# A change to a kernel

A Trainium2 kernel in raw Bass. Each change is traced through the code before it is run; then its result is given, and at the end why.

## The inputs

From the reference program:

~~~python
kernel_name = 'mk_gnn_ffn_d1_gnn_r8_944a0f'
~~~

The reference program's inputs, by name, type and shape:

~~~text
x: float32 [1250, 512]
src: int32 [40000]
dst: int32 [40000]
L0_gnn_W1: float32 [512, 256]
L0_gnn_b1: float32 [256]
L0_gnn_W2: float32 [256, 512]
L0_gnn_b2: float32 [512]
L0_ffn_W_gate: float32 [512, 8]
L0_ffn_b_gate: float32 [8]
L0_ffn_W_thr: float32 [512, 1]
L0_ffn_b_thr: float32 [1]
L0_ffn_W_exp: float32 [8, 512, 512]
L0_ffn_b_exp: float32 [8, 512]
~~~

## The kernel

This version passes the check below. Parts that the changes do not touch are left out, as marked.

~~~python
from contextlib import ExitStack
import concourse.bass as bass
from concourse import mybir
ALU = mybir.AluOpType
ACT = mybir.ActivationFunctionType
AX_X = mybir.AxisListType.X
F32 = mybir.dt.float32
F16 = mybir.dt.float16
I32 = mybir.dt.int32
I16 = mybir.dt.int16
ds = bass.ds
LN_EPS = 1e-5
MAX_THRESHOLD = 0.25
WSCALE = 64.0
def gnn_moe(nc, x, src, dst, W1, b1, W2, b2, Wg, bg, Wt, bt, We, be, out):
    N, D = x.shape
    C = W1.shape[1]
    NE = src.shape[0]
    EXP = We.shape[0]
    TILES = 10
    R = N // TILES
    KD = D // 128
    KC = C // 128
    EP = 125
# ... lines 25 to 28 left out
    HI = 5
    LO = 250
    SW = HI * LO
    WPT = 5
    NW = TILES * WPT
    PART = 4
# ... lines 35 to 41 left out
    SEG = 128
    SEGS = 3
    REC = 2 * SEGS
    HOT = SEGS * SEG
# ... lines 46 to 48 left out
    BANK = 512
# ... lines 50 to 53 left out
    with ExitStack() as ctx:
        def sb(name, shape, dt=F32):
            return ctx.enter_context(nc.sbuf_tensor(name, shape, dt))
        def sem(name):
            return ctx.enter_context(nc.semaphore(name))
        ps_g = ctx.enter_context(nc.psum_tensor("ps_g", [128, 5 * BANK], F32))
        ps_w = [ctx.enter_context(nc.psum_tensor(f"ps_w{i}", [128, BANK], F32)) for i in range(2)]
        ps_a = ctx.enter_context(nc.psum_tensor("ps_a", [128, BANK], F32))
        g_view = ps_g[:, 0:KC * SW].rearrange("p (c s) -> p c s", c=KC)
        RING = 4
        ps_exp = [ps_g[0:R, i * BANK:(i + 1) * BANK] for i in range(RING)]
        ps_gate = ps_g[0:R, RING * BANK:RING * BANK + TILES * 2 * G1].rearrange("p (t g) -> p t g", t=TILES)
        ps_t = [ps_a, ps_w[1]]
        ps_y = [ps_w[0][0:R, :]] + ps_exp
        YS = len(ps_y)
# ... lines 69 to 81 stand in the diff
        step_inv = sb("step_inv", [NW, 1])
        first_end = sb("first_end", [NW, 1])
        step_half = sb("step_half", [NW, 1])
# ... lines 85 to 89 left out
        x_sb = sb("x_sb", [R, TILES, D])
        w1_sb = sb("w1_sb", [128, KD, C])
        b1_all = sb("b1_all", [R, C])
        std_diag = [sb(f"std_diag{i}", [R, R]) for i in range(2)]
        w2_sb = sb("w2_sb", [128, KC, D])
        b2_sb = sb("b2_sb", [R, D])
# ... lines 96 to 103 stand in the diff
        early = sb("early", [128, KC * SW])
        hi_a, hi_f, lo_f, pos_f = (early[0:ROWS, k * EP * GJ:(k + 1) * EP * GJ].rearrange("p (j e) -> p j e", j=GJ)
# ... lines 106 to 121 left out
        HOTS = 8
        split = sb("split", [128, HOTS * PART * HOT], F16)
        hot = [split[0:EP, b * PART * HOT:(b + 1) * PART * HOT].rearrange("p (c h) -> p c h", c=PART) for b in range(HOTS)]
        stats1 = sb("stats1", [R, TILES, 6])
        mv1 = sb("mv1", [R, TILES, 2])
        std1 = sb("std1", [R, TILES])
# ... lines 128 to 143 stand in the diff
        rstd2 = sb("rstd2", [R, TILES])
        shift2 = sb("shift2", [R, TILES])
# ... lines 146 to 151 stand in the diff
        lg_c = sb("lg_c", [R, TILES, EXP])
        ex = sb("ex", [R, TILES, EXP])
        ex_sum = sb("ex_sum", [R, TILES])
        ex_rec = sb("ex_rec", [R, TILES])
        te = sb("te", [R, TILES])
# ... lines 157 to 164 left out
        weight = sb("weight", [R, TILES, EXP])
        weight_s = sb("weight_s", [R, EXP, TILES])
# ... lines 167 to 170 left out
        wg_in, bg_in, be_in = sem("wg_in"), sem("bg_in"), sem("be_in")
        we_in = [sem(f"we_in{i}") for i in range(2)]
# ... lines 173 to 182 left out
        r_done, r_ready = sem("r_done"), sem("r_ready")
# ... lines 184 to 187 left out
        win_done, win_out = sem("win_done"), sem("win_out")
        win_moved = [sem(f"win_moved{q}") for q in range(WPT)]
        a_summed = sem("a_summed")
        g_done = sem("g_done")
        we_hi_done, we_lo_done = sem("we_hi_done"), sem("we_lo_done")
        wg_hi_done, wg_lo_done = sem("wg_hi_done"), sem("wg_lo_done")
        deg_done, deg_ready = sem("deg_done"), sem("deg_ready")
        g_out, y_done, xb_ready, x1_ready = sem("g_out"), sem("y_done"), sem("xb_ready"), sem("x1_ready")
        ln2_stats, ln2_mv, ln2_std, ln2_rstd = sem("ln2_stats"), sem("ln2_mv"), sem("ln2_std"), sem("ln2_rstd")
        ln2_shift = sem("ln2_shift")
        xn2_ready, xn2_turned, xhi_ready, xlo_ready = sem("xn2_ready"), sem("xn2_turned"), sem("xhi_ready"), sem("xlo_ready")
        gate_done, gate_step, exps_ready = sem("gate_done"), sem("gate_step"), sem("exps_ready")
        logits_ready = sem("logits_ready")
# ... lines 201 to 206 stand in the diff
        NORM_AT = {0: 2, 1: 4, 2: 5, 3: 6}
        STD_AT = {0: 0, 2: 1, 3: 2, 4: 3, 5: 4}
        RSTD_AT = {1: 0, 3: 1, 4: 2, 5: 3, 6: 4}
        LAST_SLOT = {2: 0, 4: 1, 5: 2, 6: 3, 7: 4, 8: 5, 9: 6}
        turn_bank = [ps_g[:, (3 + k) * BANK:(4 + k) * BANK] for k in range(2)]
# ... lines 212 to 217 stand in the diff
        def fixed_of(w):
            return next(n for end, n in FIXED if w < end)
# ... lines 220 to 223 left out
        def freed_by(w):
            return w - 2 if w < EARLY + 2 else w - 3 if w < EARLY + 4 else w - 4
# ... lines 226 to 237 stand in the diff
            sp.dma_start(dst_i[:, :, :], dst.rearrange("(g j e) -> g j e", j=GJ, e=EP)).then_inc(dst_in, 16)
            sp.dma_start(src_i[:, :, :], src.rearrange("(g j e) -> g j e", j=GJ, e=EP)).then_inc(src_in, 16)
            for j in range(TILES // 2):
                if j == 1:
                    sp.dma_start(w1_sb[:, :, :], W1.rearrange("(k p) c -> p k c", p=128)).then_inc(w1_in, 16)
                sp.dma_start(x_sb[0:112, 2 * j:2 * j + 2, :],
                             x[2 * j * R:(2 * j + 2) * R, :].rearrange("(t p) d -> p t d", p=R)[0:112, :, :]).then_inc(x_in[j], 16)
            sp.dma_start(b1_all[:, :], b1.partition_broadcast(R)).then_inc(b1_in, 16)
            def load_expert(e):
                sp.dma_start(stage[e % 2][:, :].rearrange("p (k f) -> p k f", k=KD),
                             We[e, :, :].rearrange("(k p) f -> p k f", p=128)).then_inc(we_in[e % 2], 16)
# ... lines 249 to 253 left out
            sp.dma_start(bg_sb[:, 0:EXP], bg.partition_broadcast(R)).then_inc(bg_in, 16)
            sp.dma_start(bg_sb[:, EXP:G1], bt.partition_broadcast(R)).then_inc(bg_in, 16)
            load_expert(0)
            load_expert(1)
            for w in range(NW):
                i, q = w // WPT, w % WPT
                sp.wait_ge(win_out, w + 1)
                if q == 0 and i >= 3:
                    sp.wait_ge(g_done, i - 2)
# ... lines 263 to 277 stand in the diff
            nc.gpsimd.memset(ident[:, :], 0.0).then_inc(const_base, 1)
            nc.gpsimd.memset(ones[:, :], 1.0).then_inc(const_ready, 1)
# ... lines 280 to 315 left out
            pool.wait_ge(self_base, 2)
            nc.gpsimd.affine_select(out=self_pos[0:WIN, :], in_=self_pos[0:WIN, :], compare_op=ALU.not_equal, fill=1.0,
# ... lines 318 to 323 stand in the diff
                act.dma_start(x_sb[112:R, a:z, :], x.rearrange("(t p) d -> p t d", p=R)[112:R, a:z, :]).then_inc(x_rest[k], 16)
            act.wait_ge(const_ready, 2)
            nc.scalar.activation(std1[:, 0:1], eps[0:R, :], ACT.Sqrt).then_inc(ln1_warm, 1)
            act.wait_ge(lo_ready, 5)
            def low_places(q):
                nc.scalar.activation(places[q][:, :, SEG:HOT], iota_lo[:, :].unsqueeze(1).broadcast_to([EP, PART, 2 * SEG]),
                                     ACT.Copy).then_inc(lo_ready, 1)
            def positions(w):
                nc.scalar.activation(places[w % WPT][:, :, 0:SEG], iota_pos[:, :, :], ACT.Identity,
                                     bias=win_base[:, w:w + 1], scale=1.0).then_inc(pos_ready, 1)
            def deviations(j):
                act.wait_ge(ln1_mv, 2 * j + 2)
                nc.scalar.activation(std1[:, 2 * j:2 * j + 2], mv1[:, 2 * j:2 * j + 2, 1], ACT.Sqrt, bias=eps[0:R, :],
                                     scale=1.0).then_inc(ln1_std, 1)
# ... lines 338 to 383 left out
            for k in range(SLOTS):
# ... lines 385 to 389 left out
                if k + XTS < TILES:
                    turned(k + XTS)
                if k in LAST_SLOT:
                    block_out(LAST_SLOT[k])
            rectified(TILES - 1)
            for w in range(max(LAST_SLOT.values()) + 1, NW):
# ... lines 396 to 405 stand in the diff
            def deviation(i):
                act.wait_ge(ln2_mv, i + 1)
                nc.scalar.activation(std2[:, i:i + 1], mv2[:, i, 1:2], ACT.Sqrt, bias=eps[0:R, :], scale=1.0).then_inc(ln2_std, 1)
            def norm(i):
                act.wait_ge(ln2_shift, i + 1)
                if i >= 2:
                    act.wait_ge(xn2_turned, i - 1)
                nc.scalar.activation(xn[i % 2][:, :], x_sb[:, i, :], ACT.Identity, bias=shift2[:, i:i + 1],
# ... lines 414 to 443 stand in the diff
            nc.vector.tensor_reduce(cmin[:, :], dst_i[:, :, :], AX_X, ALU.min).then_inc(prep, 1)
            nc.vector.tensor_reduce(cmax[:, :], dst_i[:, :, :], AX_X, ALU.max).then_inc(prep, 1)
            dve.wait_ge(const_ready, CONSTS)
            dve.wait_ge(prep, 2)
            nc.vector.tensor_tensor(above[:, :, :], last_row[:, :].unsqueeze(1).broadcast_to([ROWS, GJ, NW]),
                                    cmin[:, :].unsqueeze(2).broadcast_to([ROWS, GJ, NW]), ALU.is_ge).then_inc(prep, 1)
            nc.vector.tensor_tensor(below[:, :, :], base_row[:, :].unsqueeze(1).broadcast_to([ROWS, GJ, NW]),
                                    cmax[:, :].unsqueeze(2).broadcast_to([ROWS, GJ, NW]), ALU.is_le).then_inc(prep, 1)
# ... lines 452 to 559 left out
            def column_sum(i):
# ... lines 561 to 563 left out
                nc.vector.tensor_tensor(a_sum, a_t[0] if i == 1 else a_sum, a_t[i % 3], ALU.add).then_inc(a_summed, 1)
            for w in range(NW):
# ... lines 566 to 568 left out
                if w >= 3 * WPT + 1 and (w - 1) % WPT == 0:
                    column_sum((w - 1) // WPT - 2)
            column_sum(TILES - 2)
# ... lines 572 to 583 stand in the diff
            dve.wait_ge(b2_in, 16)
            dve.wait_ge(bg_in, 32)
            for i in range(TILES):
                nc.vector.scalar_tensor_tensor(out=x_sb[:, i, :], in0=b2_sb[:, :], scalar=deg1[:, i:i + 1], in1=x_sb[:, i, :],
                                               op0=ALU.mult, op1=ALU.add).then_inc(xb_ready, 1)
            def turn_over(i):
                if i < TILES:
                    dve.wait_ge(xb_ready, i + 1)
                    dve.wait_ge(y_done, i + 1)
                    nc.vector.tensor_tensor(x_sb[:, i, :], ps_y[i % YS], x_sb[:, i, :], ALU.add).then_inc(x1_ready, 1)
                if 1 <= i <= TILES:
                    dve.wait_ge(ln2_std, i)
                    nc.vector.reciprocal(rstd2[:, i - 1:i], std2[:, i - 1:i]).then_inc(ln2_rstd, 1)
                if i < TILES:
                    dve.wait_ge(x1_ready, i + 1)
                    nc.vector.bn_stats(stats2[:, i, :], x_sb[:, i, :]).then_inc(ln2_stats, 1)
                if 1 <= i <= TILES:
                    dve.wait_ge(ln2_rstd, i)
                    nc.vector.scalar_tensor_tensor(out=shift2[:, i - 1:i], in0=mv2[:, i - 1, 0:1], scalar=-1.0, in1=rstd2[:, i - 1:i],
                                                   op0=ALU.mult, op1=ALU.mult).then_inc(ln2_shift, 1)
                if i < TILES:
                    dve.wait_ge(ln2_stats, i + 1)
# ... lines 606 to 613 stand in the diff
                s[0] = s[0] + 1
                dve.wait_ge(gate_step, s[0])
            def per_tile(col):
                return col[:, :].unsqueeze(2).broadcast_to([R, TILES, EXP])
            def gate_weights():
# ... lines 619 to 641 left out
                step(nc.vector.scalar_tensor_tensor(out=wnone[:, :], in0=wsum[:, :], scalar=0.0, in1=wsum[:, :],
                                                    op0=ALU.is_equal, op1=ALU.add))
                step(nc.vector.reciprocal(wrec[:, :], wnone[:, :]))
                nc.vector.tensor_tensor(weight[:, :, :], picked[:, :, :], per_tile(wrec), ALU.mult).then_inc(weight_ready, 1)
                dve.wait_ge(weight_ready, 1)
# ... lines 647 to 689 stand in the diff
            pe.wait_ge(hits_ready, 2)
            for a in range(2):
                for j in range(GJ):
                    turned = nc.tensor.transpose(ps_g[0:NW, a * BANK + j * ROWS:a * BANK + (j + 1) * ROWS], hit_idx[:, a, j, :],
                                                 ident[0:ROWS, 0:ROWS])
# ... lines 695 to 763 left out
            def count(w):
# ... lines 765 to 771 left out
                def one_step():
                    turn = pe.snap(turn_reg)
                    for p, n in enumerate(parts_of(w)):
                        pe.wait_ge(hot_ready[p], turn)
                        for c in range(n):
                            mm = nc.tensor.matmul(bank[:, 0:LO], hot[hot_at(w, p)][:, c, 0:SEG], hot[hot_at(w, p)][:, c, SEG:SEG + LO],
# ... lines 778 to 786 left out
            for w in range(NW):
                count(w)
                if w < WPT + LAG:
                    nc.tensor.matmul(ps_w[w % 2][:, 0:2], zeros[0:1, 0:128], zeros[0:1, 0:2], start=False, stop=True,
                                     skip_group_check=True).then_inc(win_done, 1)
# ... lines 792 to 804 left out
            def y_tile(i):
                pe.wait_ge(g_out, 1 + sum(i >= z for a, z in G_PARTS))
                if i >= YS:
                    pe.wait_ge(x1_ready, i - YS + 1)
                elif i >= 1:
                    pe.wait_ge(g_out, len(G_PARTS))
                for c in range(KC):
                    y = nc.tensor.matmul(ps_y[i % YS], g_sb[:, c, tokens[i]], w2_sb[:, c, :], start=(c == 0), stop=(c == KC - 1))
                y.then_inc(y_done, 1)
# ... lines 814 to 820 stand in the diff
                    t = nc.tensor.transpose(ps_t[i % 2][:, k * 128:k * 128 + R], xn[i % 2][:, k * 128:(k + 1) * 128], ident[0:R, 0:R])
                t.then_inc(xn2_turned, 1)
            def gate(i):
                pe.wait_ge(xlo_ready, i + 1)
                if i == 0:
                    pe.wait_ge(wg_lo_done, 1)
                    pe.wait_ge(g_out, len(G_PARTS))
                for k in range(KD):
                    nc.tensor.matmul(ps_gate[:, i, :], xhi[:, k, tokens[i]], wg_2[:, k, :], start=(k == 0), stop=False,
                                     skip_group_check=True)
                for k in range(KD):
# ... lines 832 to 884 stand in the diff
def kernel(**inputs):
    import numpy as _np
# ... lines 887 to 902 left out
~~~

## The check

Each version is built for the chip and then run in the instruction-level simulator with its race detector on. The run must end, and the outputs must be finite and agree with the reference within bounds. A version can fail by a data race, a semaphore race, a deadlock, NaN or inf, wrong values, a read of memory that it has not written, or a refusal by the build. The simulator fills memory that was never written with NaN and refuses most reads of bytes that still belong to an earlier tile. The race detector takes semaphore waits and drains, with what follows from them, as order. Queue order serves between TensorE's matmuls and transposes, except in the row-tile case below; on another engine it does not order a compute instruction's write after an earlier compute instruction's read, whatever the distance. It also counts as data races, when nothing orders them, two engines on one PSUM bank and 32-partition quadrant, reads included; two matmuls from different row tiles of one tiling mode into one bank and quadrant; and two Pool instructions in which different Q7 cores both read or both write the same 16 partitions, the cores being counted from each operand's start partition. A wait on an engine's compute instruction covers its earlier compute instructions. Most reads of SBUF or PSUM bytes last written under another tensor's name are refused, padding included.

## Change 1, to the kernel above

~~~diff
--- before.py
+++ after.py
@@ -69,13 +69,25 @@
         ps_first = ps_exp + [ps_w[0][0:R, :], ps_a[0:R, :], ps_w[1][0:R, :]]
         FIRST_AT = (0, 1, 2, 3, 4, 5, 6, 0, 1, 4)
         FILL_AT = TILES - RING
+        PAIRS = TILES // 2
+        UNITS = PAIRS * (EXP - 1)
+        H = D // 2
+        ps_y4 = [ps_g[:, 4 * BANK:5 * BANK], ps_g[:, 3 * BANK:4 * BANK], ps_a[:, :], ps_w[1][:, :]]
+        ps_x3 = [ps_g[:, 2 * BANK:3 * BANK], ps_g[:, 0:BANK], ps_g[:, BANK:2 * BANK]]
+        Y_AFTER = (1, 4, 6, 7)
+        X_AFTER = (3, 8, 9)
+        ps_spare = ps_w[0]
+        BLOCKS = 7
+        B11, B21, B22, T1, T2, T3, T4 = range(BLOCKS)
+        S1, S2, S3, S4 = range(4)
         ident = sb("ident", [128, 128])
         self_pos = sb("self_pos", [128, SEG + HI - 1], F16)
         self_lo = sb("self_lo", [128, 2 * LO - WIN], F16)
         iota_pos = sb("iota_pos", [EP, PART, SEG], I16)
         iota_lo = sb("iota_lo", [EP, 2 * SEG], I16)
         win_base = sb("win_base", [EP, NW])
-        places = [sb(f"places{q}", [EP, PART, HOT], I16) for q in range(WPT)]
+        places_all = sb("places", [128, WPT * PART * HOT], I16)
+        places = [places_all[0:EP, q * PART * HOT:(q + 1) * PART * HOT].rearrange("p (c h) -> p c h", c=PART) for q in range(WPT)]
         base_row = sb("base_row", [ROWS, NW])
         last_row = sb("last_row", [ROWS, NW])
         step_col = sb("step_col", [NW, 1])
@@ -96,8 +108,11 @@
         wg_sb = sb("wg_sb", [128, KD, G1])
         bg_sb = sb("bg_sb", [R, G1])
         stage = [sb(f"stage{i}", [128, KD * D]) for i in range(2)]
-        we_hi = [sb(f"we_hi{i}", [128, KD * D], F16) for i in range(2)]
-        we_lo = [sb(f"we_lo{i}", [128, KD * D], F16) for i in range(2)]
+        wb_hi = [sb(f"wb_hi{i}", [128, BLOCKS, 2, H], F16) for i in range(2)]
+        wb_lo = [sb(f"wb_lo{i}", [128, BLOCKS, 2, H], F16) for i in range(2)]
+        we_hi = wb_hi[0][:, :, :, :].rearrange("p q k f -> p (q k f)")[:, 0:KD * D]
+        we_lo = wb_lo[0][:, :, :, :].rearrange("p q k f -> p (q k f)")[:, 0:KD * D]
+        t_sum = sb("t_sum", [128, 4, 2, H])
         wg_2 = sb("wg_2", [128, KD, 2 * G1], F16)
         src_i = sb("src_i", [ROWS, GJ, EP], I32)
         dst_i = sb("dst_i", [ROWS, GJ, EP], I32)
@@ -128,16 +143,32 @@
         rstd1 = sb("rstd1", [R, TILES])
         xn = [sb(f"xn{i}", [R, D]) for i in range(2)]
         XTS = 4
-        x_t = [sb(f"x_t{i}", [128, KD, R]) for i in range(XTS)]
-        r_sb = sb("r_sb", [R, TILES, C])
+        x_t_all = sb("x_t", [128, 2 * 4 * 2 * 128])
+        x_t = [x_t_all[:, i * KD * R:(i + 1) * KD * R].rearrange("p (k t) -> p k t", k=KD) for i in range(XTS)]
+        r_all = sb("r_sb", [128, TILES * C])
+        r_sb = r_all[0:R, :].rearrange("p (t c) -> p t c", t=TILES)
         counts = [sb(f"counts{i}", [SEG, LO]) for i in range(WPT)]
-        late = sb("late", [R, 4 * SW])
-        a_t = [late[:, i * SW:(i + 1) * SW] for i in range(3)]
-        a_sum = late[:, 3 * SW:4 * SW]
-        assert EXP * D <= 4 * SW
-        be_sb = late[:, 0:EXP * D].rearrange("p (e f) -> p e f", e=EXP)
+        late = sb("late", [128, 4 * SW])
+        a_t = [late[0:R, i * SW:(i + 1) * SW] for i in range(3)]
+        a_sum = late[0:R, 3 * SW:4 * SW]
+        assert KD * N <= 4 * SW
+        xt = late[:, 0:KD * N].rearrange("p (k n) -> p k n", k=KD)
         deg1 = sb("deg1", [R, TILES])
         g_sb = early[:, :].rearrange("p (c s) -> p c s", c=KC)
+        KB = 3 * EXP
+        be_in3 = early[0:KB, 0:D]
+        be_hi = early[0:KB, D:D + D // 2].bitcast(F16)
+        be_3 = early[:, D + D // 2:2 * D].bitcast(F16)
+        w_t = early[:, 2 * D:2 * D + N // 2].bitcast(F16)
+        w_3 = sb("w_3", [R, TILES, KB])
+        w_hi = sb("w_hi", [R, TILES, EXP], F16)
+        be_mask = sb("be_mask", [KB, 1])
+        W_GROUPS = ((0, 4), (4, 8), (8, TILES))
+        s_hi = places_all[:, 0:PAIRS * 4 * 2 * 128].bitcast(F16).rearrange("p (j c k t) -> p j c k t", j=PAIRS, c=4, k=2)
+        s_lo = r_all[:, 0:PAIRS * 4 * 128].bitcast(F16).rearrange("p (j c k t) -> p j c k t", j=PAIRS, c=4, k=2)
+        S_SLOTS = 3
+        s_sum = [flat.rearrange("p (c k t) -> p c k t", c=4, k=2) for flat in
+                 (x_t_all[:, 0:1024], x_t_all[:, 1024:2048], places_all[:, PAIRS * 1024:PAIRS * 1024 + 2048].bitcast(F32))]
         stats2 = sb("stats2", [R, TILES, 6])
         mv2 = sb("mv2", [R, TILES, 2])
         std2 = sb("std2", [R, TILES])
@@ -146,6 +177,7 @@
         assert 2 * KD * N <= HOTS * PART * HOT
         xhi = split[:, 0:KD * N].rearrange("p (k n) -> p k n", k=KD)
         xlo = split[:, KD * N:2 * KD * N].rearrange("p (k n) -> p k n", k=KD)
+        assert 2 * KD * N + 128 <= HOTS * PART * HOT
         lg_a = sb("lg_a", [R, TILES, G1])
         lg_b = sb("lg_b", [R, TILES, G1])
         lg_max = sb("lg_max", [R, TILES])
@@ -201,6 +233,13 @@
         weight_ready = sem("weight_ready")
         exp_done, acc_step = sem("exp_done"), sem("acc_step")
         bias_added, out_sent = sem("bias_added"), sem("out_sent")
+        xt_ready, s_pads, s_added, s_hi_done, s_lo_done = (sem("xt_ready"), sem("s_pads"), sem("s_added"), sem("s_hi_done"),
+                                                           sem("s_lo_done"))
+        t_added, wb_hi_done, wb_lo_done = sem("t_added"), sem("wb_hi_done"), sem("wb_lo_done")
+        product_done = sem("product_done")
+        mask_ready, be_hi_done, be_ready, bias_zeroed = sem("mask_ready"), sem("be_hi_done"), sem("be_ready"), sem("bias_zeroed")
+        w_hi_done, w_3_ready, w_turned, w_t_ready, bias_done = (sem("w_hi_done"), sem("w_3_ready"), sem("w_turned"),
+                                                                sem("w_t_ready"), sem("bias_done"))
         ln1_warm = sem("ln1_warm")
         CONSTS = 7
         SLOTS = TILES
@@ -212,6 +251,7 @@
         r_bank = [ps_g[0:R, (1 + k) * BANK:(1 + k) * BANK + C] for k in range(2)]
         mean_bank = ps_g[:, 2 * BANK:2 * BANK + C]
         G_PARTS = ((0, 1), (1, 5), (5, TILES))
+        SUMS_AT = {9: 0, 10: 1, 11: 2}
         tokens = [slice(i * R, (i + 1) * R) for i in range(TILES)]
         def parts_of(w):
             return next(parts for end, parts in STEPS if w < end)
@@ -226,12 +266,16 @@
         def moved(eng, tile):
             for q in range(WPT):
                 eng.wait_ge(win_moved[q], 16 * (tile + 1))
-        def expert_loop(eng, first, body, last):
-            first()
-            with eng.Fori(0, EXP // 2 - 1) as ii:
-                body(2 * ii + 1, 1, ii)
-                body(2 * ii + 2, 0, ii)
-            last(EXP - 1, 1)
+        PRODUCT, READ = {}, {}
+        for t in range(UNITS + 1):
+            for name, u in (("P1", t), ("P7", t - 1), ("P2", t), ("P3", t - 1), ("P6", t), ("P4", t - 1), ("P5", t)):
+                if 0 <= u < UNITS:
+                    PRODUCT[name, u] = len(PRODUCT) + 1
+            for name, u in (("P1", t), ("P7", t - 1), ("P3", t - 1), ("P6", t), ("P4", t - 1), ("P5", t)):
+                if 0 <= u < UNITS:
+                    READ[name, u] = TILES + len(READ) + 1
+        def expert_of(u):
+            return 1 + u // PAIRS
         block = ctx.enter_context(nc.Block())
         @block.sync
         def _(sp):
@@ -263,15 +307,18 @@
                     sp.wait_ge(a_summed, max(i - 3, 1))
                 sp.dma_start(a_t[i % 3][q * WIN:(q + 1) * WIN, :].rearrange("p (h l) -> p h l", h=HI),
                              counts[q][0:WIN * HI, :]).then_inc(win_moved[q], 16)
-            sp.wait_ge(g_done, TILES)
-            sp.wait_ge(deg_done, 1)
-            sp.dma_start(be_sb, be.rearrange("e f -> (e f)").partition_broadcast(R).rearrange("p (e f) -> p e f", e=EXP)).then_inc(be_in, 16)
-            for e in range(2, EXP):
-                sp.wait_ge(we_lo_done, e - 1)
+            sp.wait_ge(we_lo_done, 1)
+            load_expert(2)
+            sp.wait_ge(y_done, TILES)
+            for r in range(3):
+                sp.dma_start(be_in3[r * EXP:(r + 1) * EXP, :], be[:, :]).then_inc(be_in, 16)
+            for e in range(3, EXP):
+                sp.wait_ge(wb_lo_done, BLOCKS * (e - 2))
                 load_expert(e)
-            for i in range(TILES):
-                sp.wait_ge(acc_step, TILES * (EXP - 1) + i + 1 + RING)
-                sp.dma_start(out[i * R:i * R + 112, :], x_sb[0:112, i, :]).then_inc(out_sent, 16)
+            for u in range(UNITS - PAIRS, UNITS):
+                for name, i in (("P3", 2 * (u % PAIRS)), ("P4", 2 * (u % PAIRS) + 1)):
+                    sp.wait_ge(acc_step, READ[name, u])
+                    sp.dma_start(out[i * R:i * R + 112, :], x_sb[0:112, i, :]).then_inc(out_sent, 16)
             sp.wait_ge(out_sent, 32 * TILES)
         @block.gpsimd
         def _(pool):
@@ -318,6 +365,44 @@
                                     base=-(HI - 1), pattern=[[1, SEG + HI - 1]], channel_multiplier=-HI).then_inc(self_ready, 1)
             nc.gpsimd.affine_select(out=self_lo[0:WIN, :], in_=self_lo[0:WIN, :], compare_op=ALU.not_equal, fill=1.0,
                                     base=-(LO - WIN), pattern=[[1, 2 * LO - WIN]], channel_multiplier=-1).then_inc(self_ready, 1)
+            def block_sums(e):
+                w = stage[e % 2][:, :].rearrange("p (k f) -> p k f", k=KD)
+                b11, b12, b21, b22 = w[:, 0:2, 0:H], w[:, 0:2, H:D], w[:, 2:4, 0:H], w[:, 2:4, H:D]
+                pool.wait_ge(we_in[e % 2], 16 * (e // 2 + 1))
+                if e > 1:
+                    pool.wait_ge(wb_lo_done, BLOCKS * (e - 1))
+                nc.gpsimd.tensor_tensor(t_sum[:, T1 - T1, :, :], b12, b11, ALU.subtract).then_inc(t_added, 1)
+                nc.gpsimd.tensor_tensor(t_sum[:, T3 - T1, :, :], b22, b12, ALU.subtract).then_inc(t_added, 1)
+                pool.wait_ge(t_added, 4 * (e - 1) + 1)
+                nc.gpsimd.tensor_tensor(t_sum[:, T2 - T1, :, :], b22, t_sum[:, T1 - T1, :, :], ALU.subtract).then_inc(t_added, 1)
+                pool.wait_ge(t_added, 4 * (e - 1) + 3)
+                nc.gpsimd.tensor_tensor(t_sum[:, T4 - T1, :, :], b21, t_sum[:, T2 - T1, :, :], ALU.subtract).then_inc(t_added, 1)
+            def token_sums(j):
+                total = s_sum[j % S_SLOTS]
+                a1, a2 = xt[:, 0:2, tokens[2 * j]], xt[:, 2:4, tokens[2 * j]]
+                b1, b2 = xt[:, 0:2, tokens[2 * j + 1]], xt[:, 2:4, tokens[2 * j + 1]]
+                pool.wait_ge(xt_ready, 2 * j + 2)
+                if j >= S_SLOTS:
+                    pool.wait_ge(s_lo_done, j - S_SLOTS + 1)
+                nc.gpsimd.tensor_tensor(total[:, S1, :, 0:R], b1, b2, ALU.add).then_inc(s_added, 1)
+                nc.gpsimd.tensor_tensor(total[:, S3, :, 0:R], a1, b1, ALU.subtract).then_inc(s_added, 1)
+                pool.wait_ge(s_added, 4 * j + 1)
+                nc.gpsimd.tensor_tensor(total[:, S2, :, 0:R], total[:, S1, :, 0:R], a1, ALU.subtract).then_inc(s_added, 1)
+                pool.wait_ge(s_added, 4 * j + 3)
+                nc.gpsimd.tensor_tensor(total[:, S4, :, 0:R], a2, total[:, S2, :, 0:R], ALU.subtract).then_inc(s_added, 1)
+            pool.wait_ge(win_out, NW)
+            nc.gpsimd.memset(split[:, 2 * KD * N:2 * KD * N + 4], 0.0).then_inc(s_pads, 1)
+            block_sums(1)
+            pool.wait_ge(r_done, TILES)
+            for total in s_sum:
+                nc.gpsimd.memset(total[:, :, :, R:128], 0.0).then_inc(s_pads, 1)
+            for j in range(PAIRS):
+                token_sums(j)
+            pool.wait_ge(y_done, TILES)
+            nc.gpsimd.memset(be_3[:, :], 0.0).then_inc(bias_zeroed, 1)
+            nc.gpsimd.memset(w_t[:, :], 0.0).then_inc(bias_zeroed, 1)
+            for e in range(2, EXP):
+                block_sums(e)
         @block.scalar
         def _(act):
             def load_rest(k, a, z):
@@ -396,10 +481,24 @@
                 block_out(w)
                 if w == 30:
                     act.wait_ge(we_in[0], 16)
-                    nc.scalar.activation(we_hi[0][:, :], stage[0][:, :], ACT.Copy, scale=WSCALE).then_inc(we_hi_done, 1)
+                    nc.scalar.activation(we_hi, stage[0][:, :], ACT.Copy, scale=WSCALE).then_inc(we_hi_done, 1)
                 if w == 32:
                     act.wait_ge(wg_in, 32)
                     nc.scalar.activation(wg_2[:, :, 0:G1], wg_sb[:, :, :], ACT.Copy, scale=WSCALE).then_inc(wg_hi_done, 1)
+            def high_blocks(e):
+                w = stage[e % 2][:, :].rearrange("p (k f) -> p k f", k=KD)
+                hi = wb_hi[e % 2]
+                act.wait_ge(we_in[e % 2], 16 * (e // 2 + 1))
+                if e == 2:
+                    act.wait_ge(exp_done, TILES)
+                if e > 2:
+                    act.wait_ge(product_done, PRODUCT["P4", PAIRS * (e - 2) - 1])
+                nc.scalar.activation(hi[:, B11, :, :], w[:, 0:2, 0:H], ACT.Copy, scale=WSCALE).then_inc(wb_hi_done, 1)
+                nc.scalar.activation(hi[:, B21:B22 + 1, :, :].rearrange("p q k f -> p k q f"),
+                                     w[:, 2:4, :].rearrange("p k (q f) -> p k q f", q=2), ACT.Copy, scale=WSCALE).then_inc(wb_hi_done, 1)
+                act.wait_ge(t_added, 4 * e)
+                nc.scalar.activation(hi[:, T1:T4 + 1, :, :], t_sum[:, :, :, :], ACT.Copy, scale=WSCALE).then_inc(wb_hi_done, 1)
+            high_blocks(1)
             act.wait_ge(g_done, TILES)
             for a, z in G_PARTS:
                 nc.scalar.activation(g_sb[:, :, a * R:z * R], g_view[:, :, a * R:z * R], ACT.Copy).then_inc(g_out, 1)
@@ -414,30 +513,45 @@
                                      scale=rstd2[:, i:i + 1]).then_inc(xn2_ready, 1)
             def turn(i):
                 act.wait_ge(xn2_turned, i + 1)
-                nc.scalar.activation(xhi[:, :, tokens[i]], ps_t[i % 2][:, :].rearrange("p (k t) -> p k t", k=KD)[:, :, 0:R],
-                                     ACT.Copy).then_inc(xhi_ready, 1)
-            def high_part(e, par, m):
-                act.wait_ge(we_in[1 - par], 16 * (m + 2))
-                act.wait_ge(exp_done, TILES * e)
-                nc.scalar.activation(we_hi[1 - par][:, :], stage[1 - par][:, :], ACT.Copy, scale=WSCALE).then_inc(we_hi_done, 1)
-            def first_pass():
-                for i in range(TILES + 2):
-                    if i >= 2:
-                        turn(i - 2)
-                    if 1 <= i <= TILES:
-                        norm(i - 1)
-                    if i < TILES:
-                        deviation(i)
-                act.wait_ge(we_in[1], 16)
-                nc.scalar.activation(we_hi[1][:, :], stage[1][:, :], ACT.Copy, scale=WSCALE).then_inc(we_hi_done, 1)
-                act.wait_ge(logits_ready, 1)
-                nc.scalar.activation(ex[:, :, :], lg_c[:, :, :], ACT.Exp).then_inc(exps_ready, 1)
-                nc.scalar.activation(te[:, :], lg_a[:, :, EXP], ACT.Exp, scale=-1.0).then_inc(exps_ready, 1)
-            def last_pass(e, par):
-                for i in range(TILES):
-                    act.wait_ge(acc_step, TILES * e + i + 1 + RING)
+                turned_x = ps_t[i % 2][:, :].rearrange("p (k t) -> p k t", k=KD)[:, :, 0:R]
+                nc.scalar.activation(xt[:, :, tokens[i]], turned_x, ACT.Copy).then_inc(xt_ready, 1)
+                nc.scalar.activation(xhi[:, :, tokens[i]], turned_x, ACT.Copy).then_inc(xhi_ready, 1)
+            def high_sums(j):
+                act.wait_ge(s_pads, 1 + S_SLOTS)
+                act.wait_ge(s_added, 4 * (j + 1))
+                nc.scalar.activation(s_hi[:, j, :, :, :], s_sum[j % S_SLOTS], ACT.Copy).then_inc(s_hi_done, 1)
+            for i in range(TILES + 2):
+                if i >= 2:
+                    turn(i - 2)
+                if 1 <= i <= TILES:
+                    norm(i - 1)
+                if i < TILES:
+                    deviation(i)
+                if i in SUMS_AT:
+                    high_sums(SUMS_AT[i])
+            act.wait_ge(logits_ready, 1)
+            nc.scalar.activation(ex[:, :, :], lg_c[:, :, :], ACT.Exp).then_inc(exps_ready, 1)
+            nc.scalar.activation(te[:, :], lg_a[:, :, EXP], ACT.Exp, scale=-1.0).then_inc(exps_ready, 1)
+            for j in range(len(SUMS_AT), PAIRS):
+                high_sums(j)
+            act.wait_ge(weight_ready, 1)
+            nc.scalar.activation(w_hi[:, :, :], weight[:, :, :], ACT.Copy).then_inc(w_hi_done, 1)
+            act.wait_ge(w_hi_done, 1)
+            nc.scalar.activation(w_3[:, :, 0:2 * EXP].rearrange("p t (r e) -> p t r e", r=2),
+                                 w_hi[:, :, :].unsqueeze(2).broadcast_to([R, TILES, 2, EXP]), ACT.Copy).then_inc(w_3_ready, 1)
+            high_blocks(2)
+            act.wait_ge(be_in, 48)
+            nc.scalar.activation(be_hi, be_in3, ACT.Copy).then_inc(be_hi_done, 1)
+            act.wait_ge(bias_zeroed, 2)
+            for g, (a, z) in enumerate(W_GROUPS):
+                act.wait_ge(w_turned, g + 1)
+                nc.scalar.activation(w_t[0:KB, a * R:z * R], ps_spare[0:KB, 0:(z - a) * R], ACT.Copy).then_inc(w_t_ready, 1)
+            for e in range(3, EXP):
+                high_blocks(e)
+            for u in range(UNITS - PAIRS, UNITS):
+                for name, i in (("P3", 2 * (u % PAIRS)), ("P4", 2 * (u % PAIRS) + 1)):
+                    act.wait_ge(acc_step, READ[name, u])
                     act.dma_start(out[i * R + 112:(i + 1) * R, :], x_sb[112:R, i, :]).then_inc(out_sent, 16)
-            expert_loop(act, first_pass, high_part, last_pass)
         @block.vector
         def _(dve):
             dve.wait_ge(dst_in, 16)
@@ -572,12 +686,22 @@
             dve.wait_ge(wg_hi_done, 1)
             nc.vector.scalar_tensor_tensor(out=wg_2[:, :, G1:2 * G1], in0=wg_sb[:, :, :], scalar=WSCALE,
                                            in1=wg_2[:, :, 0:G1], op0=ALU.mult, op1=ALU.subtract).then_inc(wg_lo_done, 1)
-            def low_weights(e, par):
-                dve.wait_ge(we_hi_done, e + 1)
-                nc.vector.scalar_tensor_tensor(out=we_lo[par][:, :], in0=stage[par][:, :], scalar=WSCALE, in1=we_hi[par][:, :],
-                                               op0=ALU.mult, op1=ALU.subtract).then_inc(we_lo_done, 1)
-            low_weights(0, 0)
+            dve.wait_ge(we_hi_done, 1)
+            nc.vector.scalar_tensor_tensor(out=we_lo, in0=stage[0][:, :], scalar=WSCALE, in1=we_hi,
+                                           op0=ALU.mult, op1=ALU.subtract).then_inc(we_lo_done, 1)
+            def low_block(e, q):
+                w = stage[e % 2][:, :].rearrange("p (k f) -> p k f", k=KD)
+                of = {B11: w[:, 0:2, 0:H], B21: w[:, 2:4, 0:H], B22: w[:, 2:4, H:D]}
+                dve.wait_ge(wb_hi_done, 3 * (e - 1) + (1 if q == B11 else 2 if q <= B22 else 3))
+                nc.vector.scalar_tensor_tensor(out=wb_lo[e % 2][:, q, :, :], in0=of[q] if q <= B22 else t_sum[:, q - T1, :, :],
+                                               scalar=WSCALE, in1=wb_hi[e % 2][:, q, :, :],
+                                               op0=ALU.mult, op1=ALU.subtract).then_inc(wb_lo_done, 1)
+            for q in (B11, B21, B22):
+                low_block(1, q)
             column_sum(TILES - 1)
+            for q in (T1, T2, T3, T4):
+                low_block(1, q)
+            nc.vector.tensor_reduce(be_mask[:, :], ident[0:KB, EXP:2 * EXP], AX_X, ALU.add).then_inc(mask_ready, 1)
             dve.wait_ge(deg_done, 1)
             nc.vector.tensor_copy(deg1[:, :], ps_a[0:R, 0:TILES]).then_inc(deg_ready, 1)
             dve.wait_ge(deg_ready, 1)
@@ -606,8 +730,13 @@
                     nc.vector.bn_aggr(mv2[:, i, :], stats2[:, i, :]).then_inc(ln2_mv, 1)
                 if i >= 2:
                     dve.wait_ge(xhi_ready, i - 1)
-                    nc.vector.tensor_tensor(xlo[:, :, tokens[i - 2]], ps_t[i % 2][:, :].rearrange("p (k t) -> p k t", k=KD)[:, :, 0:R],
+                    dve.wait_ge(xt_ready, i - 1)
+                    nc.vector.tensor_tensor(xlo[:, :, tokens[i - 2]], xt[:, :, tokens[i - 2]],
                                             xhi[:, :, tokens[i - 2]], ALU.subtract).then_inc(xlo_ready, 1)
+            def low_sums(j):
+                dve.wait_ge(s_hi_done, j + 1)
+                nc.vector.tensor_tensor(s_lo[:, j, :, :, :], s_sum[j % S_SLOTS], s_hi[:, j, :, :, :],
+                                        ALU.subtract).then_inc(s_lo_done, 1)
             s = [0]
             def step(ins):
                 ins.then_inc(gate_step, 1)
@@ -647,43 +776,71 @@
                 nc.vector.tensor_scalar(weight_s[:, :, :].rearrange("p e t -> p t e"), weight[:, :, :], 1.0 / WSCALE, None,
                                         ALU.mult).then_inc(weight_ready, 1)
                 dve.wait_ge(weight_ready, 2)
-            def add_expert(e, par, i):
-                dve.wait_ge(exp_done, TILES * e + i + 1)
-                if not isinstance(e, int) or 0 < e < EXP - 1:
-                    dve.wait_ge(bias_added, TILES * (e - 1) + i + 1)
-                first = isinstance(e, int) and e == 0
-                nc.vector.scalar_tensor_tensor(out=x_sb[:, i, :], in0=ps_first[FIRST_AT[i]] if first else ps_exp[(TILES * par + i) % RING],
-                                               scalar=weight_s[:, ds(e, 1), i], in1=x_sb[:, i, :],
+            def add_first(i):
+                dve.wait_ge(exp_done, i + 1)
+                nc.vector.scalar_tensor_tensor(out=x_sb[:, i, :], in0=ps_first[FIRST_AT[i]], scalar=weight_s[:, 0, i:i + 1],
+                                               in1=x_sb[:, i, :], op0=ALU.mult, op1=ALU.add).then_inc(acc_step, 1)
+            def add_bias(i):
+                dve.wait_ge(bias_done, i + 1)
+                nc.vector.tensor_tensor(x_sb[:, i, :], ps_spare[0:R, :], x_sb[:, i, :], ALU.add).then_inc(bias_added, 1)
+            def add_product(name, u, bank, i, a, z, at):
+                dve.wait_ge(product_done, PRODUCT[name, u])
+                dve.wait_ge(acc_step, READ[name, u] - 2)
+                nc.vector.scalar_tensor_tensor(out=x_sb[:, i, a:z], in0=bank[0:R, at:at + z - a],
+                                               scalar=weight_s[:, expert_of(u), i:i + 1], in1=x_sb[:, i, a:z],
                                                op0=ALU.mult, op1=ALU.add).then_inc(acc_step, 1)
-            def add_bias(e, i):
-                nc.vector.scalar_tensor_tensor(out=x_sb[:, i, :], in0=be_sb[:, ds(e, 1), :], scalar=weight[:, i, ds(e, 1)],
-                                               in1=x_sb[:, i, :], op0=ALU.mult, op1=ALU.add).then_inc(bias_added, 1)
-            def first_pass():
-                for i in range(TILES + 2):
-                    turn_over(i)
-                gate_weights()
-                for i in range(TILES):
-                    add_expert(0, 0, i)
-                    if i == 0:
-                        dve.wait_ge(be_in, 16)
-                    dve.wait_ge(acc_step, i + 1 + RING)
-                    add_bias(0, i)
-                    if i == 4:
-                        low_weights(1, 1)
-            def one_pass(e, par, m):
-                for i in range(TILES):
-                    add_expert(e, par, i)
-                    dve.wait_ge(acc_step, TILES * e + i + 1 + RING)
-                    add_bias(e, i)
-                    if i == 4:
-                        low_weights(e + 1, 1 - par)
-            def last_pass(e, par):
-                for i in range(TILES):
-                    dve.wait_ge(bias_added, TILES * (e - 1) + i + 1)
-                    add_bias(e, i)
-                    dve.wait_ge(bias_added, TILES * e + i + 1)
-                    add_expert(e, par, i)
-            expert_loop(dve, first_pass, one_pass, last_pass)
+            for i in range(TILES + 2):
+                turn_over(i)
+                if i in SUMS_AT:
+                    low_sums(SUMS_AT[i])
+            gate_weights()
+            for i in range(TILES):
+                add_first(i)
+                if i == 2:
+                    dve.wait_ge(w_hi_done, 1)
+                    nc.vector.tensor_tensor(w_3[:, :, 2 * EXP:KB], weight[:, :, :], w_hi[:, :, :], ALU.subtract).then_inc(w_3_ready, 1)
+                if i in (5, 7):
+                    low_sums(len(SUMS_AT) + (i - 5) // 2)
+            for u in range(UNITS + 1):
+                e, j = expert_of(u), u % PAIRS
+                left, right = 2 * j, 2 * j + 1
+                was_left, was_right = 2 * ((u - 1) % PAIRS), 2 * ((u - 1) % PAIRS) + 1
+                y, x = ps_y4[u % 4], ps_x3[u % 3]
+                y_was, x_was = ps_y4[(u - 1) % 4], ps_x3[(u - 1) % 3]
+                bias = j == 0 and 3 <= e < EXP
+                lows = {1: (B11, B21), 2: (B22, T1), 3: (T2, T3), 4: (T4,)}.get(j, ()) if e < EXP - 1 else ()
+                if u < UNITS:
+                    add_product("P1", u, y, left, 0, H, 0)
+                if u >= 1:
+                    add_product("P7", u - 1, y_was, was_right, H, D, 0)
+                if lows:
+                    low_block(e + 1, lows[0])
+                if bias:
+                    dve.wait_ge(acc_step, READ["P7", u - 1])
+                    add_bias(2 * (e - 3))
+                    dve.wait_ge(bias_added, 2 * (e - 3) + 1)
+                if u >= 1:
+                    add_product("P3", u - 1, x_was, was_left, 0, D, 0)
+                if u < UNITS:
+                    add_product("P6", u, y, left, H, D, 0)
+                if bias:
+                    dve.wait_ge(acc_step, READ["P6", u])
+                    add_bias(2 * (e - 3) + 1)
+                    dve.wait_ge(bias_added, 2 * (e - 3) + 2)
+                if u >= 1:
+                    add_product("P4", u - 1, y_was, was_right, 0, H, 0)
+                if lows[1:]:
+                    low_block(e + 1, lows[1])
+                if u < UNITS:
+                    add_product("P5", u, x, right, H, D, H)
+                if u == 4:
+                    dve.wait_ge(be_hi_done, 1)
+                    dve.wait_ge(bias_zeroed, 2)
+                    dve.wait_ge(mask_ready, 1)
+                    nc.vector.tensor_scalar(be_mask[:, :], be_mask[:, :], -1.0, None, ALU.mult).then_inc(mask_ready, 1)
+                    dve.wait_ge(mask_ready, 2)
+                    nc.vector.scalar_tensor_tensor(out=be_3[0:KB, :], in0=be_hi, scalar=be_mask[:, :], in1=be_in3,
+                                                   op0=ALU.mult, op1=ALU.add).then_inc(be_ready, 1)
         @block.tensor
         def _(pe):
             pe.wait_ge(const_ready, CONSTS)
@@ -814,7 +971,7 @@
             def turn(i):
                 pe.wait_ge(xn2_ready, i + 1)
                 if i > 1:
-                    pe.wait_ge(xlo_ready, i - 1)
+                    pe.wait_ge(xhi_ready, i - 1)
                 if i == 0:
                     pe.wait_ge(deg_ready, 1)
                 for k in range(KD):
@@ -832,53 +989,106 @@
                     gt = nc.tensor.matmul(ps_gate[:, i, 0:G1], xlo[:, k, tokens[i]], wg_2[:, k, 0:G1], start=False,
                                           stop=(k == KD - 1), skip_group_check=True)
                 gt.then_inc(gate_done, 1)
-            def expert_tile(e, par, i):
-                if not isinstance(e, int) or e > 0:
-                    pe.wait_ge(acc_step, TILES * e + i + 1)
-                    bank = ps_exp[(TILES * par + i) % RING]
+            def first_expert(i):
+                bank = ps_first[FIRST_AT[i]]
+                if FIRST_AT[i] in FIRST_AT[:i]:
+                    pe.wait_ge(acc_step, 1 + FIRST_AT.index(FIRST_AT[i]))
+                elif i < RING:
+                    pe.wait_ge(x1_ready, YS + 2 + i)
+                elif i == RING:
+                    pe.wait_ge(x1_ready, YS + 1)
                 else:
-                    bank = ps_first[FIRST_AT[i]]
-                    if FIRST_AT[i] in FIRST_AT[:i]:
-                        pe.wait_ge(acc_step, RING + 1 + FIRST_AT.index(FIRST_AT[i]))
-                    elif i < RING:
-                        pe.wait_ge(x1_ready, YS + 2 + i)
-                    elif i == RING:
-                        pe.wait_ge(x1_ready, YS + 1)
-                    else:
-                        pe.wait_ge(xlo_ready, TILES - 2 + i - RING)
+                    pe.wait_ge(xhi_ready, TILES - 2 + i - RING)
                 for k in range(KD):
-                    hi_w = we_hi[par][:, k * D:(k + 1) * D]
-                    lo_w = we_lo[par][:, k * D:(k + 1) * D]
+                    hi_w = we_hi[:, k * D:(k + 1) * D]
+                    lo_w = we_lo[:, k * D:(k + 1) * D]
                     nc.tensor.matmul(bank, xhi[:, k, tokens[i]], hi_w, start=(k == 0), stop=False)
                     nc.tensor.matmul(bank, xhi[:, k, tokens[i]], lo_w, start=False, stop=False)
                     mm = nc.tensor.matmul(bank, xlo[:, k, tokens[i]], hi_w, start=False, stop=(k == KD - 1))
                 mm.then_inc(exp_done, 1)
-            def first_pass():
-                pe.sem_inc(acc_step, RING)
-                for i in range(4):
-                    y_tile(i)
-                for i in range(TILES):
-                    turn(i)
-                    if i + 4 < TILES:
-                        y_tile(i + 4)
-                    if i > 0:
-                        gate(i - 1)
-                    if i == FILL_AT:
-                        pe.wait_ge(we_lo_done, 1)
-                    if i >= FILL_AT:
-                        expert_tile(0, 0, i - FILL_AT)
-                gate(TILES - 1)
-                for i in range(RING, TILES):
-                    expert_tile(0, 0, i)
-            def one_pass(e, par, m):
-                pe.wait_ge(we_lo_done, e + 1)
-                for i in range(TILES):
-                    expert_tile(e, par, i)
-            def last_pass(e, par):
-                pe.wait_ge(we_lo_done, e + 1)
-                for i in range(TILES):
-                    expert_tile(e, par, i)
-            expert_loop(pe, first_pass, one_pass, last_pass)
+            for i in range(4):
+                y_tile(i)
+            for i in range(TILES):
+                turn(i)
+                if i + 4 < TILES:
+                    y_tile(i + 4)
+                if i > 0:
+                    gate(i - 1)
+                if i == FILL_AT:
+                    pe.wait_ge(we_lo_done, 1)
+                if i >= FILL_AT:
+                    first_expert(i - FILL_AT)
+            gate(TILES - 1)
+            for i in range(RING, TILES):
+                first_expert(i)
+            def tile_of(i, k):
+                at = k * N + i * R
+                return split[:, at:at + 128], split[:, KD * N + at:KD * N + at + 128]
+            def sum_of(j, c, k):
+                return s_hi[:, j, c, k, :], s_lo[:, j, c, k, :]
+            def product(u, halves, q, out_cols, opens):
+                par = expert_of(u) % 2
+                for k, (hi_x, lo_x) in enumerate(halves):
+                    nc.tensor.matmul(out_cols, hi_x, wb_hi[par][:, q, k, :], start=(opens and k == 0), stop=False, skip_group_check=True)
+                    nc.tensor.matmul(out_cols, hi_x, wb_lo[par][:, q, k, :], start=False, stop=False, skip_group_check=True)
+                    mm = nc.tensor.matmul(out_cols, lo_x, wb_hi[par][:, q, k, :], start=False, stop=(k == 1), skip_group_check=True)
+                mm.then_inc(product_done, 1)
+            def turn_weights(g):
+                a, z = W_GROUPS[g]
+                if g == 0:
+                    pe.wait_ge(w_3_ready, 2)
+                    pe.wait_ge(acc_step, TILES)
+                else:
+                    pe.wait_ge(w_t_ready, g)
+                for i in range(a, z):
+                    t = nc.tensor.transpose(ps_spare[0:KB, (i - a) * R:(i - a + 1) * R], w_3[:, i, :], ident[0:R, 0:R])
+                t.then_inc(w_turned, 1)
+            def bias_tile(i):
+                if i == 0:
+                    pe.wait_ge(w_t_ready, len(W_GROUPS))
+                    pe.wait_ge(be_ready, 1)
+                else:
+                    pe.wait_ge(bias_added, i)
+                nc.tensor.matmul(ps_spare[0:R, :], w_t[:, tokens[i]], be_3[:, :], start=True, stop=True).then_inc(bias_done, 1)
+            for u in range(UNITS + 1):
+                e, j = expert_of(u), u % PAIRS
+                left, right = 2 * j, 2 * j + 1
+                y, x = ps_y4[u % 4][:, 0:H], ps_x3[u % 3]
+                y_was, x_was = ps_y4[(u - 1) % 4][:, 0:H], ps_x3[(u - 1) % 3]
+                j_was = (u - 1) % PAIRS
+                bias = j == 0 and 3 <= e < EXP
+                if bias:
+                    bias_tile(2 * (e - 3))
+                if u < UNITS:
+                    if u == 0:
+                        pe.wait_ge(s_pads, 1 + S_SLOTS)
+                    if j == 0:
+                        pe.wait_ge(wb_lo_done, BLOCKS * e)
+                    pe.wait_ge(acc_step, Y_AFTER[u] if u < 4 else READ["P4", u - 4])
+                    product(u, (tile_of(left, 0), tile_of(left, 1)), B11, y, True)
+                if u >= 1:
+                    pe.wait_ge(acc_step, READ["P6", u - 1])
+                    product(u - 1, (sum_of(j_was, S3, 0), sum_of(j_was, S3, 1)), T3, y_was, False)
+                if u < UNITS:
+                    pe.wait_ge(acc_step, X_AFTER[u] if u < 3 else READ["P3", u - 3])
+                    product(u, (tile_of(left, 2), tile_of(left, 3)), B21, x[:, 0:H], True)
+                if u >= 1:
+                    pe.wait_ge(acc_step, READ["P5", u - 1])
+                    product(u - 1, (sum_of(j_was, S4, 0), sum_of(j_was, S4, 1)), B22, x_was[:, H:D], False)
+                if bias:
+                    bias_tile(2 * (e - 3) + 1)
+                if u < UNITS:
+                    if e == 1:
+                        pe.wait_ge(s_lo_done, j + 1)
+                    pe.wait_ge(acc_step, READ["P1", u])
+                    product(u, (sum_of(j, S2, 0), sum_of(j, S2, 1)), T2, y, False)
+                if u >= 1:
+                    pe.wait_ge(acc_step, READ["P7", u - 1])
+                    product(u - 1, (tile_of(2 * j_was + 1, 2), tile_of(2 * j_was + 1, 3)), T4, y_was, False)
+                if u < UNITS:
+                    product(u, (sum_of(j, S1, 0), sum_of(j, S1, 1)), T1, x[:, H:D], False)
+                if 1 <= u < 1 + len(W_GROUPS):
+                    turn_weights(u - 1)
 _INS = ['x', 'src', 'dst', 'L0_gnn_W1', 'L0_gnn_b1', 'L0_gnn_W2', 'L0_gnn_b2', 'L0_ffn_W_gate', 'L0_ffn_b_gate',
         'L0_ffn_W_thr', 'L0_ffn_b_thr', 'L0_ffn_W_exp', 'L0_ffn_b_exp']
 _OUTS = [((1250, 512), 'float32')]
~~~

### Trace

1. The diff in order.
- Constants: PAIRS=5, H=256, `ps_y4` (banks g4, g3, a, w1), `ps_x3` (g2, g0, g1), `ps_spare` (w0), `Y_AFTER`, `X_AFTER`.
- SBUF: `places_all`, `wb_hi`/`wb_lo` (7 blocks), `t_sum`, `x_t_all`, `r_all`, `late` on 128 partitions with `xt`, bias views of `early`, `s_hi`, `s_lo`, `s_sum`, `w_3`, `w_hi`, `be_mask`.
- New semaphores, `SUMS_AT`, and the tables `PRODUCT` and `READ`; `expert_loop` goes.
- SP: expert loads, bias loads and stores are rewaited.
- Pool: `block_sums`, `token_sums`, memsets.
- ACT: `high_blocks`, `xt` copy, `high_sums`, bias pieces.
- DVE: `low_block`, `low_sums`, `add_first`, `add_bias`, `add_product`.
- PE: `first_expert`, `product`, `turn_weights`, `bias_tile`.

2. Shapes. `bias` runs for e=3..EXP-1, two tiles each, so ten tiles give EXP=8, UNITS=35 and KB=24. `xt` needs 4*1250=5000 of 5000 columns. `s_hi` takes 5120 of the 7680 columns of `places_all`, and the third `s_sum` ends at 7168. `s_lo` takes 2560 f32 columns, which is 10*C with C=256. `w_t` ends at 1649 of 2500. All fit. SBUF growth is about 12288+8192+192+1124 bytes; the total cannot be formed because declarations are left out.

3. Algebra. With A=[[a1,a2],[b1,b2]], S1=b1+b2, S2=S1-a1, S3=a1-b1, S4=a2-S2; T1=b12-b11, T2=b22-T1, T3=b22-b12, T4=b21-T2. Bank y gathers P1, P6, P7, P4; bank x gathers P2 on 0:H and P5+P3 on H:D. The left tile receives P1+P2 and P1+P6+P5+P3; the right receives P1+P6+P7+P4 and P1+P6+P7+P5. These are the four Winograd outputs, with T4's sign already turned.

4. Does P5's `start=False` on x[:,H:D] add to stale data? P2 opens the bank with start on all 128 output rows; by the Trainium skill's PSUM page that clears the written bits over the whole 2 KiB bank in those quadrants, so P5 overwrites. Closed.

5. Are the 128-wide reads of `tile_of` written? For i=9, k=3 the low slice ends at 10003, and Pool's memset covers 10000:10004 after `win_out` 50. PE waits `s_pads` 4, and `gate(9)` waited for all of `xlo`. The sums' columns 125:128 are zeroed under the same wait. Closed.

6. Reuse of old buffers. `late` is rewritten by `xt` after `g_done` 10, and PE's `turn(0)` waits `deg_ready`. `early` is zeroed and loaded after `y_done` 10. `wb_hi[0]` waits `exp_done` 10 for expert 2; expert 3 waits for P4 of unit 4. `t_sum` waits `wb_lo_done` 7*(e-1). `s_sum` slot 0 at j=3 waits `s_lo_done` 1. Each previous reader is covered.

7. PSUM. First uses: unit 0 in g4 waits 1, which lies behind the gate reads; g3 waits 4 (tile 3); a waits 6 (tile 5); w1 waits 7 (tile 6); g2, g0, g1 wait 3, 8, 9 (tiles 2, 7, 8). Spare w0 waits 10. In a middle trip, u=10: P1 waits READ P4(6), P7(9) waits READ P6(9), P3(9) waits READ P5(9), P6(10) waits READ P1(10). Every write to a bank follows its last DVE read.

8. Does anything wait in a ring? DVE's `low_sums(0)` comes after `turn_over(9)`, which gives ACT the ninth `ln2_shift` and tenth `ln2_mv`, so ACT reaches `high_sums(0)`. At u=6 `low_block(3,B11)` needs ACT past P4(4), issued by PE at t=5 on reads DVE made earlier. `block_sums(3)` needs `wb_lo_done` 14, complete at u=4. No ring appears.

9. Bias. `be_mask` is 1 on rows 8..15, then -1, so `be_3` holds high, low, high against `w_hi`, `w_hi`, low weights; unused rows are zeroed. `w_3_ready` 2 needs both ACT and DVE. Each `add_bias` waits for prior `acc_step` updates and is waited for in turn. Closed.

10. DVE accumulation into `x_sb` rests on `dve.wait_ge(acc_step, READ[name, u] - 2)`. It leaves the immediately preceding accumulation unfinished. Can two neighbours touch the same bytes? The middle sequence is P1(u), P7(u-1), P3(u-1), P6(u), P4(u-1), P5(u). P5(u) writes tile right, H:D; then P1(u+1) writes another tile; then P7(u) updates right, H:D. P7's wait reaches P5 exactly. Other neighbours differ in tile or half. At t=0, P1, P6, P5 are also disjoint.

11. The last trip, u=35: `if u < UNITS` removes P1(35). With READ values: there are 3 reads at t=0 and six for each of t=1..34, so P5(34) is read number 207 and READ is 217; P7(34) is 218. P7(34) therefore waits only `acc_step` 216, which is P4(33). P5(34) updates `x_sb[:, 9, 256:512]`, since right=2*4+1=9, and P7(34) has was_right=9 with columns H:D: the same bytes, both read and written.

12. Does another wait order them? P7(34) also waits `product_done` for P7(34). PE issues that product after `pe.wait_ge(acc_step, READ["P6", u - 1])`, with P6(34)=215. The wait on READ P5 belongs to P3(34), later on PE. On DVE P5(34) is the last call of trip 34 and P7(34) the first at u=35, so no other DVE instruction, and no wait but P7(34)'s own, lies between. The sum 217 is thus never awaited before P7(34).

13. Does DVE's own queue suffice? The Trainium skill's Vector page says the pipeline flush does not make a same-engine read-after-write safe, and measured stale reads between consecutive operations with no semaphore. P7(34) reads what P5(34) has just written, the very case the `- 2` wait handles elsewhere.

14. Forecast: the algebra, banks, buffer reuse and deadlock suspicions close. The remaining fault is certain in the issue order: the last P5 and P7 on tile 9 are adjacent dependent accumulations with no wait covering the first. The race detector should report that pair.

Verdict before the run: it fails with a data race (chance of passing: 8 in 100).

### Result

The version failed with a data race.

~~~text
RaceCondition: Single-core race (core 0)
READ(x_sb) without proper synchronization with prior op WRITE(x_sb) which is DVE instruction #558, but this READ is only synchronized with DVE instructions through #557.
Prior Instruction I-4135 : DVE TensorScalarPtr wait:S[acc_step]>=215 out=[dt.float32@x_sb_set+4864:[[5120, 125], [1, 256]]] in=[dt.float32@ps_g_set+256:[[2560, 125], [1, 256]], dt.float32@weight_s_set+79:[[80, 125], [1, 1]], dt.float32@x_sb_set+4864:[[5120, 125], [1, 256]]] op0=AluOpType.mult reverse0=False op1=AluOpType.add reverse1=False apply_transpose=False is_tensor_scalar_addr=False is_scalar_tensor_tensor=True is_tensor_tensor_scan=False negate_second_output=False  update:S[acc_step]++1
Current Instruction I-4138 : DVE TensorScalarPtr wait:S[acc_step]>=216 out=[dt.float32@x_sb_set+4864:[[5120, 125], [1, 256]]] in=[dt.float32@ps_a_set:[[512, 125], [1, 256]], dt.float32@weight_s_set+79:[[80, 125], [1, 1]], dt.float32@x_sb_set+4864:[[5120, 125], [1, 256]]] op0=AluOpType.mult reverse0=False op1=AluOpType.add reverse1=False apply_transpose=False is_tensor_scalar_addr=False is_scalar_tensor_tensor=True is_tensor_tensor_scan=False negate_second_output=False  update:S[acc_step]++1
~~~

## Trying a fix

Steps 11 and 12 found this fault: DVE #558 (I-4135) is P5 of unit 34, I-4138 is P7 of unit 34 on the same `x_sb` bytes, and its wait for 216 stops at #557. A repair can supply 217, in that one call.

~~~diff
--- before.py
+++ after.py
@@ -786,5 +786,5 @@
             def add_product(name, u, bank, i, a, z, at):
                 dve.wait_ge(product_done, PRODUCT[name, u])
-                dve.wait_ge(acc_step, READ[name, u] - 2)
+                dve.wait_ge(acc_step, READ[name, u] - (1 if (name, u) == ("P7", UNITS - 1) else 2))
                 nc.vector.scalar_tensor_tensor(out=x_sb[:, i, a:z], in0=bank[0:R, at:at + z - a],
                                                scalar=weight_s[:, expert_of(u), i:i + 1], in1=x_sb[:, i, a:z],
~~~

The last P7 now waits for 217, which the completion of P5 of unit 34 supplies. That P5 stands earlier in the same DVE queue and does not depend on P7, so no ring arises. P3 and P4 of unit 34 wait for 217 and 218 and touch other bytes than their direct neighbours. No count or space changes. The remaining risk is a wrong value or a fault in left-out lines that the race hid. Chance of passing: 90 in 100.

The patched version passed the check.

The pass confirms that this pair was the only fault the check found, and that the middle trips need no tighter count; the patched version was not run on a chip. The patch cures the fault: the last P7 waits for the increment of P5 itself, and no other call changes. It gives up only the overlap of those two dependent accumulations. The same wait could stand in the unit loop, before the P7 call at `u == UNITS`.

## Why change 1 failed

The check decides: DVE queue order does not stand in for a wait between a write and a read of the same bytes. The Trainium skill's Vector page agrees that such a read needs a semaphore. Before the change, each `add_expert` and `add_bias` update came after a wait by count for the previous update of its tile.

Chip harm is unclear: the page measured stale reads of a scalar and of a tail, not of two equal 256-column ranges.

The trace in hindsight. The forecast was right, and by the true cause. Steps 11 and 12 decided it, and both hold: they recounted the last trip and found that no other wait, on DVE or behind the product on PE, covers P5. Step 10's claim that the `- 2` wait suffices on the other trips is supported by the patched version, which keeps it there and passes. That pass also settles, for the check, the PSUM, padding, bias and deadlock doubts closed in steps 4 to 9. Step 2 formed no space total, because declarations are left out; the simulator run shows that the build accepted the allocations.

To carry over. When a wait trails an accumulation chain by a fixed count because an unrelated update sits between dependent ones, recount the final trip, where a guard may drop that update and make the dependent pair adjacent.
